# A change to a kernel

A Trainium2 kernel in raw Bass. Each change is traced through the code before it is run; then its result is given, and at the end why.

## The inputs

From the reference program:

~~~python
kernel_name = 'mk_gnn_resnorm_d4_gnn_r32_2a4489'
~~~

The reference program's inputs, by name, type and shape:

~~~text
x: float32 [3125, 64]
src: int32 [103125]
dst: int32 [103125]
edge_attr_64: float32 [103125, 64]
edge_type_8: int32 [103125]
edge_weight1: float32 [103125, 1]
L0_gnn_weight: float32 [8, 64, 64]
L0_gnn_h_bias: float32 [64]
L0_gnn_loop_weight: float32 [64, 64]
L1_gnn_W: float32 [64, 64]
L1_gnn_b: float32 [64]
L1_gnn_gamma: float32 [64]
L1_gnn_beta: float32 [64]
L3_gnn_W1: float32 [64, 64]
L3_gnn_b1: float32 [64]
L3_gnn_W2: float32 [64, 64]
L3_gnn_b2: float32 [64]
L3_gnn_linear_coef: float32 [64, 1]
~~~

## The kernel

This version passes the check below. Parts that the changes do not touch are left out, as marked.

~~~python
import concourse.bass as bass
from concourse import mybir
N = 3125
F = 64
E = 103125
R = 8
P = 128
NT = -(-N // P)
TAIL = N - (NT - 1) * P
J = 15
BE = P * J
NB = -(-E // BE)
assert NB % 2 == 0
LAST = E - BE
REPEATED = ((NB - 1) * BE - LAST) // J
# ... lines 16 to 19 left out
PAIRS = [(0, 1, 2), (3, 4, 5), (6, 7)]
TRIO = 3
TRIOS = J // TRIO
# ... lines 23 to 28 stand in the diff
ALU = mybir.AluOpType
ACT = mybir.ActivationFunctionType
AX = mybir.AxisListType.X
GNN0, GNN1, GNN2, GNN3 = range(4)
def build(nc, A, out):
    def sb(name, shape, dt=F32):
        return nc.alloc_sbuf_tensor(name, list(shape), dt)
    def sem(name):
        return nc.alloc_semaphore(name)
    table = [nc.dram_tensor("table_typed", (N * R, F), F32, kind="Internal").ap(),
# ... lines 39 to 45 stand in the diff
    iota_row = sb("iota_row", [P, P])
    iota_tile = sb("iota_tile", [P, NT])
    row_no = sb("row_no", [P, 1])
    ident = sb("ident", [P, P])
    ones = sb("ones", [P, P])
    zero_mat = sb("zero_mat", [P, P])
    src_i = sb("src_i", [P, NB * J], I32)
    dst_i = sb("dst_i", [P, NB * J], I32)
    type_i = sb("type_i", [P, NB * J], I32)
    typed_i = sb("typed_i", [P, NB * J], I32)
# ... lines 56 to 64 left out
    earlier = sb("earlier", [P, NB * J])
    inside = earlier
    scat_i = sb("scat_i", [P, NB * J], I32)
    first_f = sb("first_f", [1, NB])
    first = sb("first", [P, NB])
    win_i = sb("win_i", [P, NB], I32)
    win_t = sb("win_t", [P, NB], I32)
    win_lo = sb("win_lo", [P, NB])
# ... lines 73 to 79 stand in the diff
    xc = sb("xc", [P, NT, F])
    tmp = sb("tmp", [P, NT, F])
    agg = sb("agg", [P, NT, W1])
    seed = sb("seed", [P, NT, W1])
    stat = sb("stat", [P, NT])
# ... lines 85 to 92 stand in the diff
    g_bias = sb("g_bias", [P, F])
    gamma = sb("gamma", [P, F])
    beta = sb("beta", [P, F])
# ... lines 96 to 98 left out
    mlp_b2 = sb("mlp_b2", [P, F])
    coef = sb("coef", [P, F])
    idx = sb("idx", [P, 2, J], I32)
# ... lines 102 to 104 left out
    far_idx = sb("far_idx", [P, 2, J], I32)
    attn = sb("attn", [P, 2, J])
    weighted = sb("weighted", [P, J, W1])
    ends_row = [sb(f"ends_row{s}", [4, BE], BF16) for s in range(2)]
    take_src = sb("take_src", [4, P], BF16)
# ... lines 110 to 124 stand in the diff
    spread = [sb(f"spread{s}", [P, SLOT_ROWS, W1]) for s in range(2)]
    spread_hot = sb("spread_hot", [P, 2, P])
# ... lines 127 to 133 stand in the diff
    far_x = [halves[0][:, s * J * F:(s + 1) * J * F].rearrange("p (j f) -> p j f", f=F) for s in range(2)]
    parts = [a[:, 0:3 * J * W1 // 2 + 1].bitcast(BF16)[:, 0:3 * J * W1].rearrange("p (k j f) -> p k j f", k=3, f=W1)
             for a in (halves[1], seed[:, :, :].rearrange("p t f -> p (t f)"))]
# ... lines 137 to 141 left out
    sums = [nc.alloc_psum_tensor(f"sums{g}", [P, 512], F32) for g in range(4)]
    bank_t = nc.alloc_psum_tensor("bank_t", [P, 512], F32)
    bank_h = nc.alloc_psum_tensor("bank_h", [P, 512], F32)
    wide = [nc.alloc_psum_tensor(f"wide{g}", [P, 512], F32) for g in range(2)]
    part = [bank_t[:, 384:384 + W1], bank_h[:, 384:384 + W1]]
    degs = wide[0][:, 0:NT]
    src_in, dst_in, x_in, wts_in, w_in = sem("src_in"), sem("dst_in"), sem("x_in"), sem("wts_in"), sem("w_in")
# ... lines 149 to 168 stand in the diff
    out_done = sem("out_done")
    src_hot_ready = sem("src_hot_ready")
# ... lines 171 to 173 left out
    ends_loaded = sem("ends_loaded")
    ends_cast = sem("ends_cast")
    ends_out = sem("ends_out")
    cleared = sem("cleared")
    landed = [sem("landed0"), sem("landed1")]
    scatter_ready = sem("scatter_ready")
    pool_seen = sem("pool_seen")
# ... lines 181 to 183 left out
    parts_out = sem("parts_out")
    final_in = sem("final_in")
    class Sems:
        def __init__(self, way):
            self.rows_in = [sem(f"{way}_rows_in{s}") for s in range(2)]
            self.idx_staged = sem(f"{way}_idx_staged")
# ... lines 190 to 192 left out
    class SumSems(Sems):
        def __init__(self, way):
            super().__init__(way)
            self.main_done = sem(f"{way}_main_done")
# ... lines 197 to 200 left out
    class AttendSems(Sems):
        def __init__(self, way):
            super().__init__(way)
            self.windowed = True
            self.win_in = [sem(f"{way}_win_in{s}") for s in range(2)]
# ... lines 206 to 223 left out
    near, far, attend = SumSems("near"), SumSems("far"), AttendSems("attend")
# ... lines 225 to 228 left out
    def casts_of(S):
        return TRIOS if S is near or not S.windowed else 2 * TRIOS
    finals = [t[:, :, :] for t in spread]
    for big in (*whole, *halves):
# ... lines 233 to 238 stand in the diff
                body(i, False)
            body(NB // 2 - 1, True)
        else:
            with eng.Fori(0, NB // 2) as i:
                body(i, False)
# ... lines 244 to 255 left out
    with nc.Block() as block:
        @block.sync
        def _(sp):
            flat_w = A["edge_weight1"].rearrange("e o -> (e o)")
            for t, a, s in ((src_i, A["src"], src_in), (type_i, A["edge_type_8"], src_in),
                            (dst_i, A["dst"], dst_in)):
                sp.dma_start(t[:, 0:(NB - 1) * J].rearrange("p (b j) -> p b j", j=J), edges(a)).then_inc(s, 16)
                sp.dma_start(t[:, (NB - 1) * J:], a[LAST:E].rearrange("(p j) -> p j", j=J)).then_inc(s, 16)
# ... lines 264 to 284 stand in the diff
                    sp.dma_start(ends_row[s][:, :], ends[:, bass.ds(2 * i + s, 1), :].rearrange("r b e -> r (b e)"))\
# ... lines 286 to 305 stand in the diff
                def body(i, last):
                    load(i, 0, i * (2 * BE))
# ... lines 308 to 320 stand in the diff
            sp.wait_ge(out_done, 32)
        @block.gpsimd
        def _(pool):
            pool.iota(iota_row[:, :], pattern=[[1, P]], base=0, channel_multiplier=0,
                      allow_small_or_imprecise_dtypes=True).then_inc(consts, 1)
            pool.iota(iota_tile[:, :], pattern=[[1, NT]], base=0, channel_multiplier=0,
                      allow_small_or_imprecise_dtypes=True).then_inc(consts, 1)
# ... lines 328 to 378 stand in the diff
                if layer == GNN0:
                    pool.wait_ge(flag_ready, 1)
                pool.wait_ge(near.main_done, SLOTS + (layer + 1) * NB)
                far_way(pool, lambda: gathers(layer, far, layer * NB))
# ... lines 383 to 398 stand in the diff
                            in_offset=bass.IndirectOffsetOnAxis(ap=far_idx[:, s, j:j + 1], axis=0)).then_inc(S.rows_in[s], 16)
# ... lines 400 to 408 stand in the diff
                            pool.sem_inc(pool_seen, 1)
                            if q == 0 and not last:
                                fetch(s, v + 2)
                            pool.wait_ge(landed[n % 2], i * (16 * TRIO * TRIOS) + 16 * TRIO * (n // 2 + 1))
                            pool.sem_inc(pool_seen, 1)
                            if q == 1:
                                pool.sem_inc(S.blocks_in, 1)
                            for k in range(TRIO):
                                j = q * TRIO + k
                                pool.indirect_dma_start(
                                    out=scattered[n % 2][k][:, :],
                                    out_offset=bass.IndirectOffsetOnAxis(ap=idx[:, s, j:j + 1], axis=0),
                                    in_=rows[s][:, j, :], in_offset=None, compute_op=ALU.add).then_inc(landed[n % 2], 16)
                pool.sem_inc(S.blocks_in, 1)
                fetch(0, 0)
                fetch(1, 1)
# ... lines 425 to 431 stand in the diff
            act.dma_start(x[:, 0:NT - 1, :], A["x"][0:(NT - 1) * P, :].rearrange("(t p) f -> p t f", p=P))\
# ... lines 433 to 443 stand in the diff
            for h in range(2):
                q = slice(h * F, (h + 1) * F)
                act.dma_start(mlp1[q, q], A["L3_gnn_W1"]).then_inc(wts_in, 16)
                act.dma_start(mlp2[q, q], A["L3_gnn_W2"]).then_inc(wts_in, 16)
                act.dma_start(mlp_b1[q, :], A["L3_gnn_b1"].rearrange("(f o) -> f o", o=1)).then_inc(wts_in, 16)
            def copy_transposed(base):
# ... lines 450 to 471 stand in the diff
                def transposed(v, u):
                    n = len(PAIRS[u]) * P
                    act.wait_ge(S.t_ready, 3 * v + u + 1)
                    act.activation(eaT[u][:, 0:n], bank_t[:, 0:n], ACT.Copy).then_inc(S.t_copied, 1)
# ... lines 476 to 481 left out
                def weighted_part(v, s, k):
                    act.wait_ge(S.part_ready, 2 * v + k + 1)
                    act.activation(parts[s][:, k, :, :], weighted[:, :, :], ACT.Copy).then_inc(S.part_cast, 1)
                def body(i, last):
                    for s in range(2):
                        v = 2 * i + s
                        ahead = not (last and s == 1)
                        if ahead:
                            transposed(v + 1, 0)
                            hidden(v + 1, 0)
                        act.wait_ge(S.logit_ready, v + 1)
                        act.activation(attn[:, s, :], logit[:, s, :], ACT.Exp).then_inc(S.attn_ready, 1)
                        if ahead:
                            transposed(v + 1, 1)
                        weighted_part(v, s, 0)
                        if ahead:
                            hidden(v + 1, 1)
                            transposed(v + 1, 2)
                        weighted_part(v, s, 1)
# ... lines 501 to 506 stand in the diff
                                           sums[2 + (s + q) % 2][:, 0:TRIO * W1].rearrange("p (j f) -> p j f", f=W1),
                                           ACT.Copy).then_inc(S.seen_copied, 1)
                for u in range(len(PAIRS)):
# ... lines 510 to 520 stand in the diff
        @block.tensor
        def _(pe):
            pe.sem_inc(near.main_done, SLOTS)
            pe.sem_inc(near.merged, SLOTS)
            pe.sem_inc(far.merged, FAR_SLOTS)
            pe.sem_inc(src_hot_used, SLOTS)
            pe.sem_inc(attend.unit_done, SLOTS * len(PAIRS))
            pe.sem_inc(near.broadcast, SLOTS * TRIOS)
            def transpose_nodes(base):
                for g in range(-(-NT // 4)):
                    if g >= 2:
                        pe.wait_ge(tr_copied, base + g - 1)
                    for k in range(min(4, NT - 4 * g)):
                        last = pe.transpose((bank_t, bank_h)[g % 2][0:F, k * P:(k + 1) * P], x[:, 4 * g + k, :], ident[:, :])
                    last.then_inc(tr_done, 1)
            def start_sums(lhsT):
                for g, (t0, t1) in enumerate(BANK_TILES):
                    for t in range(t0, t1):
                        lhs, rhs = lhsT(t)
                        pe.matmul(sums[g][:, (t - t0) * W1:(t - t0 + 1) * W1], lhs, rhs,
                                  start=(t == t0), stop=True, skip_group_check=True)
            def merge(slot, done):
                for g, (t0, t1) in enumerate(BANK_TILES):
                    last = pe.matmul(sums[g][:, 0:(t1 - t0) * W1], spread_hot[:, slot, :],
                                     spread[slot][:, t0:t1, :].rearrange("p t f -> p (t f)"),
                                     start=False, stop=True, skip_group_check=True)
                last.then_inc(done, 1)
            def unit_transpose(S, v, k, s, u):
# ... lines 549 to 551 left out
                for c, q in enumerate(PAIRS[u]):
                    at = min(2 * q, J - 2) * F
                    last = pe.transpose(bank_t[:, c * P:(c + 1) * P], ea[s][:, at:at + P], ident[:, :])
                last.then_inc(S.t_ready, 1)
# ... lines 556 to 562 left out
            def unit_out(S, v, u):
# ... lines 564 to 566 left out
                for c, q in enumerate(PAIRS[u]):
                    at = min(2 * q, J - 2) * F
                    last = pe.matmul(wide[at // 512][:, at % 512:at % 512 + P], hidT[u][:, c * P:(c + 1) * P],
# ... lines 570 to 581 left out
                def body(i, last):
                    for s in range(2):
                        v = 2 * i + s
                        if layer == GNN1:
                            pe.wait_ge(src_hot_ready, v + 1)
                            for j in range(J):
                                mm = pe.matmul(degs, src_hot[s][:, j, :], src_tile[s][:, j, :],
                                               start=False, stop=True, skip_group_check=True)
                            mm.then_inc(src_hot_used, 1)
                        pe.wait_ge(S.hot_ready, v0 + v + 1)
                        pe.wait_ge(S.rows_in[s], (i + v0 // 2) * (16 * J) + 16 * J)
                        for j in range(J):
                            mm = pe.matmul(part[s], hot[s][:, j, :], rows[s][:, j, :], start=(j == 0), stop=(j == J - 1))
                        mm.then_inc(S.main_done, 1)
                        if layer == GNN0:
                            for n in (0, 1):
                                broadcast(S, v, i, s, n, take_src, wide)
                        pe.wait_ge(S.spread_ready, v0 + v + 1)
                        merge(s, S.merged)
                        if layer == GNN0:
                            for n in range(2, TRIOS):
                                broadcast(S, v, i, s, n, take_src, wide)
                blocks(pe, body, False)
            def far_blocks(v0):
                def body(i, last):
                    for s in range(2):
                        for j in range(J):
                            pe.wait_ge(far.spread_ready, (v0 + 2 * i + s) * J + j + 1)
                            merge((s + j) % 2, far.merged)
                blocks(pe, body, False)
            def attend_blocks(S):
# ... lines 613 to 630 left out
                def sum_same(v, s, after):
                    pe.wait_ge(S.weighted, v + 1)
                    pe.wait_ge(S.compared, after + SLOTS)
                    for q in range(TRIOS):
                        pe.wait_ge(S.seen_copied, v * TRIOS + q + 1)
                        for k in range(TRIO):
                            j = q * TRIO + k
                            for p in range(3):
                                mm = pe.matmul(sums[2 + (s + q) % 2][:, k * W1:(k + 1) * W1], src_same[s][:, j, :],
                                               parts[s][:, p, j, :], start=(p == 0), stop=(p == 2))
                        mm.then_inc(S.seen, 1)
                def body(i, last):
                    for s in range(2):
# ... lines 644 to 650 left out
                        def src(*trios):
                            for q in trios:
                                cast(v, i, s, of_dst + q)
                        def dst(*trios):
# ... lines 655 to 681 left out
                pe.sem_inc(S.broadcast, SLOTS * casts_of(S))
# ... lines 683 to 686 left out
                for n in range(of_dst):
                    cast(0, 0, 0, n)
# ... lines 689 to 708 stand in the diff
            transpose_nodes(-(-NT // 4))
            pe.wait_ge(tr_copied, 2 * -(-NT // 4))
            for g in range(-(-NT // 4)):
# ... lines 712 to 718 stand in the diff
            pe.matmul(degs, zero_mat[:, :], iota_tile[:, :], start=True, stop=True, skip_group_check=True)
            start_sums(lambda t: (ident[:, :], seed[:, t, :]))
            near_blocks(GNN1, NB)
# ... lines 722 to 729 left out
        def _(dve):
            steps = [0]
            def step(ins):
                steps[0] += 1
                ins.then_inc(dve_step, 1)
                dve.wait_ge(dve_step, steps[0])
# ... lines 736 to 740 left out
            def inverse_root(a):
                roots[0] += 1
                step(dve.reciprocal(a[:, :], a[:, :]))
                dve.sem_inc(root_in, 1)
# ... lines 745 to 754 left out
            def read_sums(layer, all_near):
                dve.wait_ge(near.merged, SLOTS + all_near)
                far_way(dve, lambda: far_blocks(layer, layer * NB))
                for g, (t0, t1) in enumerate(BANK_TILES):
                    last = dve.tensor_copy(agg[:, t0:t1, :], sums[g][:, 0:(t1 - t0) * W1].rearrange("p (t f) -> p t f", f=W1))
# ... lines 760 to 836 left out
            def near_blocks(layer, v0):
# ... lines 838 to 844 left out
                def body(i, last):
                    for s in range(2):
# ... lines 847 to 859 left out
                        dve.tensor_tensor(spread[s][:, 0:NT, :], part[s].unsqueeze(1).to_broadcast([P, NT, W1]),
                                          win_mask[:, bass.ds(v, 1), :].rearrange("p b t -> p (b t)").unsqueeze(2)
                                          .to_broadcast([P, NT, W1]), ALU.mult).then_inc(S.spread_ready, 1)
                        if layer == GNN0:
                            for n in range(TRIOS):
                                dve.wait_ge(S.broadcast, TRIOS * (v + SLOTS) + n + 1)
                                for k in range(TRIO):
                                    c = v * J + n * TRIO + k
                                    mm = dve.scalar_tensor_tensor(
                                        same[s][:, n * TRIO + k, :], bank_of(wide, s, n, S)[:, k * P:(k + 1) * P], src_f[:, bass.ds(c, 1)],
                                        before[:, :], ALU.is_equal, ALU.mult, accum_out=earlier[:, bass.ds(c, 1)])
                                mm.then_inc(S.compared, 1)
                one_hots(0, 0)
                blocks(dve, body, True)
            def far_blocks(layer, v0):
                S = far
                def body(i, last):
                    for s in range(2):
                        v = 2 * i + s
                        dve.wait_ge(S.rows_in[s], (i + v0 // 2) * (16 * J) + 16 * J)
                        for j in range(J):
                            q = (s + j) % 2
                            g = (v0 + v) * J + j
                            dve.wait_ge(S.merged, g + FAR_SLOTS - 1)
                            dve.tensor_scalar(far_mask[:, q, :], iota_tile[:, :], far_hi[:, bass.ds(v * J + j, 1)],
                                              None, ALU.is_equal).then_inc(S.mask_done, 1)
                            one_hot(spread_hot[:, q, :], iota_row[:, :], far_lo[:, bass.ds(v * J + j, 1)],
                                    edge_scale(layer, s, j, v * J + j))
                            dve.wait_ge(S.mask_done, g + 1)
                            dve.tensor_tensor(spread[q][:, 0:NT, :],
                                              rows[s][:, j, :].unsqueeze(1).to_broadcast([P, NT, W1]),
                                              far_mask[:, q, :].unsqueeze(2).to_broadcast([P, NT, W1]), ALU.mult)\
                               .then_inc(S.spread_ready, 1)
                blocks(dve, body, False)
                dve.wait_ge(S.merged, FAR_SLOTS + (v0 + NB) * J)
            dve.sem_inc(attend.msg_done, 1)
            dve.sem_inc(attend.mlp_copied, 1)
            dve.sem_inc(attend.t_copied, 1)
            dve.sem_inc(attend.seen_copied, SLOTS)
            for S in (near, attend):
                dve.sem_inc(S.compared, SLOTS)
            dve.sem_inc(prod_used, 2)
# ... lines 902 to 906 left out
            dve.memset(spread[0][:, :, :], 0.0).then_inc(cleared, 1)
            for s in range(2):
                dve.memset(rows[s][:, :, F:W1], 1.0)
                dve.memset(msg[s][:, :, F:W1], 1.0)
# ... lines 911 to 940 stand in the diff
                                   dst_i[:, :].rearrange("p (b j) -> p b j", j=J), per_block, ALU.subtract))
# ... lines 942 to 948 stand in the diff
                                   win_hi[:, :].unsqueeze(2).to_broadcast([P, NB, NT]), ALU.is_equal))
            step(dve.tensor_scalar(inside[:, :], rel[:, :], 0.0, None, ALU.is_ge))
            step(dve.tensor_scalar(outside[:, :], rel[:, :], float(WINDOW), None, ALU.is_lt))
            step(dve.tensor_tensor(inside[:, :], inside[:, :], outside[:, :], ALU.mult))
            step(dve.tensor_scalar(outside[:, :], inside[:, :], -1.0, 1.0, ALU.mult, ALU.add))
# ... lines 954 to 959 stand in the diff
            step(dve.memset(rel[0:REPEATED, (NB - 1) * J:], -1.0))
            step(dve.tensor_single_scalar(tmp_i[:, :], dst_i[:, :], P - 1, ALU.bitwise_and))
# ... lines 962 to 969 left out
            step(dve.tensor_single_scalar(tmp_i[:, :], src_i[:, :], 7, ALU.arith_shift_right))
            step(dve.tensor_copy(src_hi[:, :], tmp_i[:, :]))
            step(dve.tensor_copy(src_f[:, :], src_i[:, :]))
# ... lines 973 to 982 stand in the diff
            layer_norm(tmp[:, :, :], x[:, :, :])
            dve.sem_inc(x_ready, 1)
            step(dve.tensor_scalar(stat[:, :], agg[:, :, F], 1.0, None, ALU.add))
# ... lines 986 to 997 left out
            dve.sem_inc(scatter_ready, 1)
            step(dve.memset(seed[:, :, F:W1], 1.0))
            for g in range(-(-NT // 4)):
                n = min(4, NT - 4 * g)
                dve.wait_ge(prod_done, NT + g + 1)
                dve.tensor_tensor(seed[:, 4 * g:4 * g + n, 0:F], wide[g % 2][:, 0:n * F].rearrange("p (t f) -> p t f", f=F),
                                  dinv[:, 4 * g:4 * g + n].unsqueeze(2).to_broadcast([P, n, F]), ALU.mult)\
                   .then_inc(prod_used, 1)
            dve.wait_ge(prod_used, 2 + NT + -(-NT // 4))
            dve.sem_inc(table_ready, 1)
            dve.sem_inc(seed_ready, 1)
# ... lines 1009 to 1016 left out
            dve.sem_inc(gelu_in, 1)
# ... lines 1018 to 1024 left out
            dve.sem_inc(table_ready, 1)
            dve.sem_inc(seed_ready, 1)
# ... lines 1027 to 1033 left out
            dve.sem_inc(table_ready, 1)
            dve.sem_inc(seed_ready, 1)
            dve.wait_ge(hi_ready, 1)
            step(dve.tensor_tensor(tmp[:, :, :], x[:, :, :], x_parts[:, :, 0, :], ALU.subtract))
            dve.sem_inc(rest_ready, 1)
            dve.wait_ge(mid_ready, 1)
# ... lines 1040 to 1046 stand in the diff
                step(dve.tensor_tensor(finals[k - 1][:, 0:NT, :], finals[k - 1][:, 0:NT, :], finals[k][:, 0:NT, :], ALU.add))
            step(dve.tensor_tensor(finals[0][:, 0:NT, :], finals[0][:, 0:NT, :], finals[2][:, 0:NT, :], ALU.add))
            step(dve.tensor_tensor(agg[:, :, :], finals[0][:, 0:NT, :], finals[4][:, 0:NT, :], ALU.add))
# ... lines 1050 to 1057 left out
            dve.sem_inc(table_ready, 1)
# ... lines 1059 to 1061 left out
def kernel(**inputs):
# ... lines 1063 to 1066 left out
    arrays, A = {}, {}
    for name in INPUTS:
        a = np.ascontiguousarray(inputs[name])
        arrays["in_" + name] = a
        A[name] = nc.dram_tensor("in_" + name, a.shape, mybir.dt.from_np(a.dtype), kind="ExternalInput").ap()
# ... lines 1072 to 1075 left out
~~~

## The check

Each version is built for the chip and then run in the instruction-level simulator with its race detector on. The run must end, and the outputs must be finite and agree with the reference within bounds. A version can fail by a data race, a semaphore race, a deadlock, NaN or inf, wrong values, a read of memory that it has not written, or a refusal by the build. The simulator fills memory that was never written with NaN and refuses most reads of bytes that still belong to an earlier tile. The race detector takes semaphore waits and drains, with what follows from them, as order. Queue order serves between TensorE's matmuls and transposes, except in the row-tile case below; on another engine it does not order a compute instruction's write after an earlier compute instruction's read, whatever the distance. It also counts as data races, when nothing orders them, two engines on one PSUM bank and 32-partition quadrant, reads included; two matmuls from different row tiles of one tiling mode into one bank and quadrant; and two Pool instructions in which different Q7 cores both read or both write the same 16 partitions, the cores being counted from each operand's start partition. A wait on an engine's compute instruction covers its earlier compute instructions. Most reads of SBUF or PSUM bytes last written under another tensor's name are refused, padding included.

## Change 1, to the kernel above

~~~diff
--- before.py
+++ after.py
@@ -23,6 +23,8 @@
 assert TRIOS % 2 == 1
 SLOT_ROWS = NT + 1
 EPS = 1e-5
+STAGE_TILES = 3
+STAGES = -(-NT // STAGE_TILES)
 F32 = mybir.dt.float32
 BF16 = mybir.dt.bfloat16
 I32 = mybir.dt.int32
@@ -39,7 +41,8 @@
              nc.dram_tensor("table_gcn", (N, F), F32, kind="Internal").ap(),
              nc.dram_tensor("table_sym", (N, F), F32, kind="Internal").ap(),
              nc.dram_tensor("table_attn", (N, F), F32, kind="Internal").ap()]
-    table_parts = nc.dram_tensor("table_parts", (N, 3 * F), BF16, kind="Internal").ap()
+    table_parts = nc.dram_tensor("table_parts", ((NT + 1) * P, 3 * F), BF16,
+                                 kind="Internal").ap()
     scattered = [[nc.dram_tensor(f"scattered{g}_{k}", (P * SLOT_ROWS, W1), F32, kind="Internal").ap()
                   for k in range(TRIO)] for g in range(2)]
     ends = nc.dram_tensor("ends", (4, NB, BE), BF16, kind="Internal").ap()
@@ -73,7 +76,6 @@
     win_hi = sb("win_hi", [P, NB])
     win_mask = sb("win_mask", [P, NB, NT])
     win_f = sb("win_f", [P, NB])
-    win_row = sb("win_row", [P, NB], I32)
     any_col = sb("any_col", [P, 1])
     any_i = sb("any_i", [1, 1], I32)
     x = sb("x", [P, NT, F])
@@ -85,8 +87,7 @@
     stat2 = sb("stat2", [P, NT])
     dinv = sb("dinv", [P, NT])
     deg_out = sb("deg_out", [P, NT])
-    stage = sb("stage", [P, 2, R * F])
-    w_types = sb("w_types", [F, R, F])
+    w_types = sb("w_types", [F + 1, R, F])
     w_loop = sb("w_loop", [F, W1])
     w_gcn = sb("w_gcn", [F, F])
     h_bias = sb("h_bias", [P, F])
@@ -110,15 +111,13 @@
     take_dst = sb("take_dst", [4, P], BF16)
     before = sb("before", [P, P])
     win_x = [sb(f"win_x{s}", [P, 3 * F], BF16) for s in range(2)]
-    win_idx = sb("win_idx", [P, 2], I32)
     whole = [h[:, :, :].rearrange("p j e -> p (j e)") for h in hot]
-    ends_i, last_i = (whole[0][r, :].bitcast(I32) for r in (slice(0, NB - 1), slice(64, 65)))
-    ends_f, last_f = ends_i.bitcast(F32), last_i.bitcast(F32)
-    ends_a, last_a = (whole[1][r, 0:BE // 2].bitcast(BF16) for r in (slice(0, NB - 1), slice(64, 65)))
-    ends_b, last_b = (whole[1][r, BE // 2:BE].bitcast(BF16) for r in (slice(0, NB - 1), slice(64, 65)))
+    ends_i = whole[0][0:NB, :].bitcast(I32)
+    ends_ab = [whole[1][0:NB, k * BE // 2:(k + 1) * BE // 2].bitcast(BF16) for k in range(2)]
     logit = sb("logit", [P, 2, J])
     prod = sb("prod", [P, J, F])
     mlp_out = [sb(f"mlp_out{s}", [P, J, F]) for s in range(2)]
+    repeated = [m[0:1, :, :].rearrange("p j f -> p (j f)").bitcast(BF16)[:, 0:REPEATED * J] for m in mlp_out]
     ea = [sb(f"ea{s}", [P, J * F]) for s in range(2)]
     eaT = [sb(f"eaT{u}", [P, 3 * P]) for u in range(3)]
     hidT = [sb(f"hidT{u}", [P, 3 * P]) for u in range(3)]
@@ -127,7 +126,8 @@
     far_mask = sb("far_mask", [P, 2, NT])
     shared = sb("shared", [P, 2 * J * P])
     halves = [shared[:, s * J * P:(s + 1) * J * P] for s in range(2)]
-    xT = shared[0:F, 0:NT * P]
+    xT = shared[0:F + 1, 0:NT * P]
+    stage = [a[:, :, :].rearrange("p t f -> p (t f)")[:, 0:STAGE_TILES * R * F] for a in (tmp, agg, seed, xc, spread[1])]
     x_parts = shared[:, 0:NT * 3 * F // 2].bitcast(BF16).rearrange("p (t k f) -> p t k f", k=3, f=F)
     dst_hot = [halves[0][:, s * J * P // 2:(s + 1) * J * P // 2].bitcast(BF16).rearrange("p (j e) -> p j e", e=P)
                for s in range(2)]
@@ -149,20 +149,21 @@
     consts = sem("consts")
     zeroed = sem("zeroed")
     dve_step = sem("dve_step")
-    pool_copied = sem("pool_copied")
     first_cast = sem("first_cast")
     first_bc = sem("first_bc")
     any_sum = sem("any_sum")
     any_col_ready = sem("any_col_ready")
     flag_ready = sem("flag_ready")
-    prep_ready = sem("prep_ready")
     idx0_ready = sem("idx0_ready")
     x_ready = sem("x_ready")
     tr_done = sem("tr_done")
     tr_copied = sem("tr_copied")
     prod_done = sem("prod_done")
     prod_used = sem("prod_used")
-    stage_out = [sem("stage_out0"), sem("stage_out1")]
+    staged = sem("staged")
+    stage_out = [sem(f"stage_out{g}") for g in range(len(stage))]
+    types_in = sem("types_in")
+    bias_ready = sem("bias_ready")
     seed_ready = sem("seed_ready")
     table_ready = sem("table_ready")
     table_out = sem("table_out")
@@ -233,6 +234,8 @@
         finals.append(big[:, 0:SLOT_ROWS * W1].rearrange("p (t f) -> p t f", f=W1))
     def edges(a):
         return a[0:(NB - 1) * BE].rearrange("(b p j) -> p b j", p=P, j=J)
+    def index_of(layer):
+        return typed_i if layer == GNN0 else src_i
     def blocks(eng, body, peel):
         if peel:
             with eng.Fori(0, NB // 2 - 1) as i:
@@ -264,21 +267,16 @@
             sp.dma_start(weight[:, 0:(NB - 1) * J].rearrange("p (b j) -> p b j", j=J), edges(flat_w))\
               .then_inc(w_in, 16)
             sp.dma_start(weight[:, (NB - 1) * J:], flat_w[LAST:E].rearrange("(p j) -> p j", j=J)).then_inc(w_in, 16)
-            for r, name in ((0, "src"), (2, "dst")):
-                if r:
-                    sp.wait_ge(ends_cast, 8)
-                sp.dma_start(ends_i[:, :], A[name][0:(NB - 1) * BE].rearrange("(b e) -> b e", e=BE)).then_inc(ends_loaded, 16)
-                sp.dma_start(last_i[:, :], A[name][LAST:E].rearrange("(o e) -> o e", o=1)).then_inc(ends_loaded, 16)
-                sp.wait_ge(ends_cast, 8 * (r // 2) + 8)
-                for k, (most, last) in enumerate(((ends_a, last_a), (ends_b, last_b))):
-                    sp.dma_start(ends[r + k, 0:NB - 1, :], most[:, :]).then_inc(ends_out, 16)
-                    sp.dma_start(ends[r + k, NB - 1:NB, :], last[:, :]).then_inc(ends_out, 16)
-            for t in range(NT):
-                n = P if t < NT - 1 else TAIL
-                sp.wait_ge(table_ready, t + 1)
-                sp.dma_start(table[GNN0][t * P * R:(t * P + n) * R, :].rearrange("(p r) f -> p (r f)", r=R),
-                             stage[0:n, t % 2, :]).then_inc(stage_out[t % 2], 16)
-            sp.wait_ge(ends_out, 16 * 8)
+            for g in range(STAGES):
+                t0, t1 = g * STAGE_TILES, min(NT, (g + 1) * STAGE_TILES)
+                n = P if t1 < NT else TAIL
+                assert n == P or t1 - t0 == 1
+                sp.wait_ge(staged, t1)
+                sp.dma_start(table[GNN0][t0 * P * R:(t0 * P + (t1 - t0 - 1) * P + n) * R, :]
+                             .rearrange("(t p r) f -> p t (r f)", p=n, r=R),
+                             stage[g % len(stage)][0:n, 0:(t1 - t0) * R * F].rearrange("p (t q) -> p t q", q=R * F))\
+                  .then_inc(stage_out[g % len(stage)], 16)
+            sp.wait_ge(ends_out, 16 * 12)
             def ends_load(i, last):
                 for s in range(2):
                     sp.wait_ge(near.broadcast, TRIOS * (2 * i + s) + TRIOS)
@@ -286,20 +284,24 @@
                       .then_inc(near.ends_in[s], 16)
             blocks(sp, ends_load, False)
             for layer, source in ((GNN1, seed), (GNN2, seed), (GNN3, x)):
-                sp.wait_ge(table_ready, NT + layer)
+                sp.wait_ge(table_ready, layer)
                 sp.dma_start(table[layer][0:(NT - 1) * P, :].rearrange("(t p) f -> p t f", p=P),
                              source[:, 0:NT - 1, 0:F]).then_inc(table_out, 16)
                 sp.dma_start(table[layer][(NT - 1) * P:N, :], source[0:TAIL, NT - 1, 0:F]).then_inc(table_out, 16)
             sp.wait_ge(parts_ready, 1)
             sp.dma_start(table_parts[0:(NT - 1) * P, :].rearrange("(t p) f -> p t f", p=P),
                          x_parts[:, 0:NT - 1, :, :].rearrange("p t k f -> p t (k f)")).then_inc(parts_out, 16)
-            sp.dma_start(table_parts[(NT - 1) * P:N, :],
-                         x_parts[0:TAIL, NT - 1, :, :].rearrange("p k f -> p (k f)")).then_inc(parts_out, 16)
+            for t in (NT - 1, NT):
+                sp.dma_start(table_parts[t * P:(t + 1) * P, :],
+                             x_parts[:, NT - 1, :, :].rearrange("p k f -> p (k f)")).then_inc(parts_out, 16)
             def attributes(S):
                 def load(i, s, start):
                     sp.wait_ge(S.broadcast, casts_of(S) * (2 * i + s) + casts_of(S))
                     sp.dma_start(ends_row[s][:, :], ends[:, bass.ds(2 * i + s, 1), :].rearrange("r b e -> r (b e)"))\
                       .then_inc(S.ends_in[s], 16)
+                    if S.windowed:
+                        first_node = sp.value_load(win_i[0:1, bass.ds(2 * i + s, 1)], min_val=0, max_val=N - 1)
+                        sp.dma_start(win_x[s][:, :], table_parts[bass.ds(first_node, P), :]).then_inc(S.win_in[s], 16)
                     sp.wait_ge(S.unit_done, 3 * (2 * i + s) + 3)
                     sp.dma_start(ea[s][:, :], A["edge_attr_64"][bass.ds(start, BE), :]
                                  .rearrange("(p j) f -> p (j f)", j=J)).then_inc(S.ea_in[s], 16)
@@ -308,13 +310,14 @@
                     load(i, 1, LAST if last else i * (2 * BE) + BE)
                 blocks(sp, body, True)
             sp.wait_ge(flag_ready, 1)
+            sp.wait_ge(parts_out, 48)
             attend_way(sp, attributes)
             for g in range(2):
                 sp.wait_ge(landed[g], 16 * TRIO * (1 + NB * TRIOS // 2))
                 for k in range(TRIO):
                     sp.dma_start(finals[g * TRIO + k].rearrange("p t f -> p (t f)"),
                                  scattered[g][k].rearrange("(p t) f -> p (t f)", p=P)).then_inc(final_in, 16)
-            sp.wait_ge(table_ready, NT + 4)
+            sp.wait_ge(table_ready, 4)
             sp.dma_start(out[0:(NT - 1) * P, :].rearrange("(t p) f -> p t f", p=P), x[:, 0:NT - 1, :])\
               .then_inc(out_done, 16)
             sp.dma_start(out[(NT - 1) * P:N, :], x[0:TAIL, NT - 1, :]).then_inc(out_done, 16)
@@ -328,51 +331,46 @@
             pool.iota(row_no[:, :], pattern=[[0, 1]], base=0, channel_multiplier=1,
                       allow_small_or_imprecise_dtypes=True).then_inc(consts, 1)
             def gathers(layer, S, v0):
-                index = typed_i if layer == GNN0 else src_i
                 def body(i, last):
                     for s in range(2):
                         v = 2 * i + s
                         if S is near:
-                            pool.wait_ge(S.main_done, v0 + v + 1)
+                            pool.wait_ge(S.idx_staged, v0 + v + 1)
+                            pool.sem_inc(pool_seen, 1)
                         else:
                             pool.wait_ge(S.merged, (v0 + v) * J + J)
-                        pool.tensor_copy(idx[:, s, :], index[:, bass.ds(v * J, J)]).then_inc(S.idx_staged, 1)
-                        pool.wait_ge(S.idx_staged, 1)
-                        pool.sem_clear(S.idx_staged)
+                            pool.tensor_copy(idx[:, s, :], index_of(layer)[:, bass.ds(v * J, J)]).then_inc(S.idx_staged, 1)
+                            pool.wait_ge(S.idx_staged, 1)
+                            pool.sem_clear(S.idx_staged)
                         for j in range(J):
                             pool.indirect_dma_start(
                                 out=rows[s][:, j, 0:F], out_offset=None, in_=table[layer][:, :],
                                 in_offset=bass.IndirectOffsetOnAxis(ap=idx[:, s, j:j + 1], axis=0),
                             ).then_inc(S.rows_in[s], 16)
                 blocks(pool, body, False)
-            pool.wait_ge(consts, 3)
-            for n in range(2):
-                pool.wait_ge(ends_loaded, 32 * (n + 1))
+            for n, name in enumerate(("src", "dst")):
                 if n:
-                    pool.wait_ge(ends_out, 16 * 4)
-                at = 8 * n
-                for i_, f_, a_, b_ in ((ends_i, ends_f, ends_a, ends_b), (last_i, last_f, last_a, last_b)):
-                    pool.tensor_copy(f_[:, :], i_[:, :]).then_inc(ends_cast, 1)
-                    pool.wait_ge(ends_cast, at + 1)
-                    pool.tensor_copy(a_[:, :], f_[:, :]).then_inc(ends_cast, 1)
-                    pool.wait_ge(ends_cast, at + 2)
-                    pool.tensor_tensor(b_[:, :], f_[:, :], a_[:, :], ALU.subtract).then_inc(ends_cast, 1)
-                    pool.wait_ge(ends_cast, at + 3)
-                    at += 3
-                pool.memset(last_a[:, 0:REPEATED * J], -1.0).then_inc(ends_cast, 1)
-                pool.wait_ge(ends_cast, at + 1)
-                pool.memset(last_b[:, 0:REPEATED * J], 0.0).then_inc(ends_cast, 1)
-                pool.wait_ge(ends_cast, at + 2)
-            pool.wait_ge(cleared, 1)
-            for g in range(2):
-                for k in range(TRIO):
-                    pool.dma_start(scattered[g][k].rearrange("(p t) f -> p (t f)", p=P),
-                                   spread[0][:, :, :].rearrange("p t f -> p (t f)")).then_inc(landed[g], 16)
+                    pool.wait_ge(ends_cast, 1)
+                pool.dma_start(ends_i[0:NB - 1, :], A[name][0:(NB - 1) * BE].rearrange("(b e) -> b e", e=BE))\
+                    .then_inc(ends_loaded, 16)
+                pool.dma_start(ends_i[NB - 1:NB, :], A[name][LAST:E].rearrange("(o e) -> o e", o=1)).then_inc(ends_loaded, 16)
+                if n == 0:
+                    pool.wait_ge(cleared, 1)
+                    for g in range(2):
+                        for k in range(TRIO):
+                            pool.dma_start(scattered[g][k].rearrange("(p t) f -> p (t f)", p=P),
+                                           spread[0][:, :, :].rearrange("p t f -> p (t f)")).then_inc(landed[g], 16)
+                pool.wait_ge(ends_cast, n + 1)
+                for k in range(2):
+                    row = ends[2 * n + k]
+                    pool.dma_start(row[0:NB - 1, :], ends_ab[k][0:NB - 1, :]).then_inc(ends_out, 16)
+                    pool.dma_start(row[NB - 1:NB, REPEATED * J:], ends_ab[k][NB - 1:NB, REPEATED * J:]).then_inc(ends_out, 16)
+                    pool.dma_start(row[NB - 1:NB, 0:REPEATED * J], repeated[k]).then_inc(ends_out, 16)
             pool.wait_ge(idx0_ready, 1)
             for layer in range(3):
                 if layer == GNN0:
-                    pool.wait_ge(stage_out[0], 16 * ((NT + 1) // 2))
-                    pool.wait_ge(stage_out[1], 16 * (NT // 2))
+                    for g in range(len(stage)):
+                        pool.wait_ge(stage_out[g], 16 * (1 + (STAGES - 1 - g) // len(stage)))
                 else:
                     pool.wait_ge(table_out, 32 * layer)
                 gathers(layer, near, layer * NB)
@@ -383,16 +381,10 @@
             def scatters(S):
                 def fetch(s, v):
                     if S.windowed:
-                        pool.tensor_copy(win_idx[:, s:s + 1], win_row[:, bass.ds(v, 1)]).then_inc(S.idx_staged, 1)
-                    else:
-                        pool.tensor_copy(far_idx[:, s, :], dst_i[:, bass.ds(v * J, J)]).then_inc(S.idx_staged, 1)
+                        return
+                    pool.tensor_copy(far_idx[:, s, :], dst_i[:, bass.ds(v * J, J)]).then_inc(S.idx_staged, 1)
                     pool.wait_ge(S.idx_staged, 1)
                     pool.sem_clear(S.idx_staged)
-                    if S.windowed:
-                        pool.indirect_dma_start(
-                            out=win_x[s][:, :], out_offset=None, in_=table_parts[:, :],
-                            in_offset=bass.IndirectOffsetOnAxis(ap=win_idx[:, s:s + 1], axis=0)).then_inc(S.win_in[s], 16)
-                        return
                     for j in range(J):
                         pool.indirect_dma_start(
                             out=far_x[s][:, j, :], out_offset=None, in_=table[GNN3][:, :],
@@ -400,9 +392,6 @@
                 def body(i, last):
                     for s in range(2):
                         v = 2 * i + s
-                        pool.tensor_copy(idx[:, s, :], scat_i[:, bass.ds(v * J, J)]).then_inc(S.idx_staged, 1)
-                        pool.wait_ge(S.idx_staged, 1)
-                        pool.sem_clear(S.idx_staged)
                         for q in range(TRIOS):
                             n = s * TRIOS + q
                             pool.wait_ge(S.seen_copied, v * TRIOS + q + 1 + SLOTS)
@@ -425,7 +414,7 @@
                 blocks(pool, body, True)
             pool.wait_ge(scatter_ready, 1)
             pool.wait_ge(table_out, 32 * GNN3)
-            pool.wait_ge(parts_out, 32)
+            pool.wait_ge(parts_out, 48)
             attend_way(pool, scatters)
         @block.scalar
         def _(act):
@@ -433,11 +422,11 @@
                .then_inc(x_in, 16)
             act.wait_ge(zeroed, 1)
             act.dma_start(x[0:TAIL, NT - 1, :], A["x"][(NT - 1) * P:N, :]).then_inc(x_in, 16)
-            act.dma_start(w_types[:, :, :], A["L0_gnn_weight"].rearrange("r i o -> i r o")).then_inc(wts_in, 16)
-            act.dma_start(w_loop[:, 0:F], A["L0_gnn_loop_weight"]).then_inc(wts_in, 16)
+            act.dma_start(w_types[0:F, :, :], A["L0_gnn_weight"].rearrange("r i o -> i r o")).then_inc(types_in, 16)
+            act.dma_start(h_bias[:, :], A["L0_gnn_h_bias"].partition_broadcast(P)).then_inc(types_in, 16)
+            act.dma_start(w_loop[:, 0:F], A["L0_gnn_loop_weight"]).then_inc(types_in, 16)
             act.dma_start(w_gcn[:, :], A["L1_gnn_W"]).then_inc(wts_in, 16)
-            for t, name in ((h_bias, "L0_gnn_h_bias"), (g_bias, "L1_gnn_b"), (gamma, "L1_gnn_gamma"),
-                            (beta, "L1_gnn_beta"), (mlp_b2, "L3_gnn_b2")):
+            for t, name in ((g_bias, "L1_gnn_b"), (gamma, "L1_gnn_gamma"), (beta, "L1_gnn_beta"), (mlp_b2, "L3_gnn_b2")):
                 act.dma_start(t[:, :], A[name].partition_broadcast(P)).then_inc(wts_in, 16)
             act.dma_start(coef[:, :], A["L3_gnn_linear_coef"].rearrange("f o -> (f o)").partition_broadcast(P))\
                .then_inc(wts_in, 16)
@@ -450,22 +439,41 @@
                 for g in range(-(-NT // 4)):
                     n = min(4, NT - 4 * g) * P
                     act.wait_ge(tr_done, base + g + 1)
-                    act.activation(xT[:, 4 * g * P:4 * g * P + n], (bank_t, bank_h)[g % 2][0:F, 0:n], ACT.Copy)\
+                    act.activation(xT[0:F, 4 * g * P:4 * g * P + n], (bank_t, bank_h)[g % 2][0:F, 0:n], ACT.Copy)\
                        .then_inc(tr_copied, 1)
             roots = [0]
             def root(a):
                 roots[0] += 1
                 act.wait_ge(root_in, roots[0])
                 act.activation(a[:, :], a[:, :], ACT.Sqrt).then_inc(root_done, 1)
+            def stage_idx(layer):
+                def body(i, last):
+                    for s in range(2):
+                        v = 2 * i + s
+                        act.wait_ge(near.main_done, layer * NB + v + 1)
+                        act.activation(idx[:, s, :], index_of(layer)[:, bass.ds(v * J, J)], ACT.Copy).then_inc(near.idx_staged, 1)
+                blocks(act, body, False)
             copy_transposed(0)
+            for t in range(NT):
+                g = t // STAGE_TILES
+                act.wait_ge(prod_done, t + 1)
+                if t % STAGE_TILES == 0 and g >= len(stage):
+                    act.wait_ge(stage_out[g % len(stage)], 16 * (g // len(stage)))
+                act.activation(stage[g % len(stage)][:, t % STAGE_TILES * R * F:(t % STAGE_TILES + 1) * R * F],
+                               wide[t % 2][:, :], ACT.Copy).then_inc(staged, 1)
+                act.sem_inc(prod_used, 1)
+            act.wait_ge(idx0_ready, 1)
+            stage_idx(GNN0)
             root(stat2)
             copy_transposed(-(-NT // 4))
             root(dinv)
+            stage_idx(GNN1)
             root(stat2)
             act.wait_ge(gelu_in, 1)
             act.activation(xc[:, :, :], tmp[:, :, :], ACT.Gelu).then_inc(gelu_done, 1)
             root(stat2)
             root(stat)
+            stage_idx(GNN2)
             root(stat)
             root(stat2)
             def mlp(S):
@@ -501,6 +509,7 @@
                         if ahead:
                             hidden(v + 1, 2)
                         act.wait_ge(S.blocks_in, v + 1)
+                        act.activation(idx[:, s, :], scat_i[:, bass.ds(v * J, J)], ACT.Copy)
                         for q in range(TRIOS):
                             act.wait_ge(S.seen, v * TRIOS + q + 1)
                             act.activation(rows[s][:, q * TRIO:(q + 1) * TRIO, :],
@@ -510,11 +519,11 @@
                     transposed(0, u)
                     hidden(0, u)
                 blocks(act, body, True)
-            act.wait_ge(table_ready, NT + GNN3)
+            act.wait_ge(table_ready, GNN3)
             act.activation(x_parts[:, :, 0, :], x[:, :, :], ACT.Copy).then_inc(hi_ready, 1)
             act.wait_ge(rest_ready, 1)
             act.activation(x_parts[:, :, 1, :], tmp[:, :, :], ACT.Copy).then_inc(mid_ready, 1)
-            act.wait_ge(wts_in, 16 * 15)
+            act.wait_ge(wts_in, 16 * 12)
             act.wait_ge(flag_ready, 1)
             attend_way(act, mlp)
             root(stat2)
@@ -689,20 +698,23 @@
                 for q in range(TRIOS):
                     take(0, 0, 0, q)
                 blocks(pe, body, True)
+            pe.wait_ge(x_in, 32)
             pe.wait_ge(x_ready, 1)
             transpose_nodes(0)
-            pe.wait_ge(wts_in, 16 * 15)
+            pe.wait_ge(first_cast, 1)
+            pe.matmul(sums[0][:, 0:NB], ones[0:1, :], first_f[0:1, :], start=True, stop=True).then_inc(first_bc, 1)
+            pe.wait_ge(types_in, 48)
+            pe.wait_ge(bias_ready, 1)
             pe.wait_ge(tr_copied, -(-NT // 4))
             for t in range(NT):
                 pe.wait_ge(prod_used, t + 1)
                 pe.matmul(wide[t % 2][:, :], xT[:, t * P:(t + 1) * P], w_types[:, :, :].rearrange("i r o -> i (r o)"),
                           start=True, stop=True).then_inc(prod_done, 1)
-            start_sums(lambda t: (xT[:, t * P:(t + 1) * P], w_loop[:, :]))
-            pe.wait_ge(first_cast, 1)
-            pe.matmul(wide[0][:, 0:NB], ones[0:1, :], first_f[0:1, :], start=True, stop=True).then_inc(first_bc, 1)
             pe.wait_ge(any_col_ready, 1)
-            pe.matmul(wide[1][0:1, 0:1], any_col[:, 0:1], ones[:, 0:1], start=True, stop=True).then_inc(any_sum, 1)
+            pe.matmul(sums[1][0:1, 0:1], any_col[:, 0:1], ones[:, 0:1], start=True, stop=True).then_inc(any_sum, 1)
             pe.wait_ge(flag_ready, 1)
+            start_sums(lambda t: (xT[0:F, t * P:(t + 1) * P], w_loop[:, :]))
+            pe.wait_ge(prod_used, 2 + NT)
             near_blocks(GNN0, 0)
             far_way(pe, lambda: far_blocks(0))
             pe.wait_ge(x_ready, 2)
@@ -712,7 +724,7 @@
                 pe.wait_ge(prod_used, NT + g + 1)
                 for k in range(min(4, NT - 4 * g)):
                     t = 4 * g + k
-                    mm = pe.matmul(wide[g % 2][:, k * F:(k + 1) * F], xT[:, t * P:(t + 1) * P], w_gcn[:, :],
+                    mm = pe.matmul(wide[g % 2][:, k * F:(k + 1) * F], xT[0:F, t * P:(t + 1) * P], w_gcn[:, :],
                                    start=True, stop=True)
                 mm.then_inc(prod_done, 1)
             pe.wait_ge(seed_ready, 1)
@@ -911,30 +923,30 @@
             step(dve.memset(ones[:, :], 1.0))
             dve.wait_ge(consts, 3)
             step(dve.tensor_scalar(ident[:, :], iota_row[:, :], row_no[:, 0:1], None, ALU.is_equal))
+            dve.sem_inc(x_ready, 1)
+            dve.memset(xT[F:F + 1, :], 1.0)
+            dve.memset(repeated[0], -1.0)
+            step(dve.memset(repeated[1], 0.0))
             step(dve.tensor_scalar(before[:, :], iota_row[:, :], row_no[:, 0:1], None, ALU.is_lt))
             step(dve.tensor_scalar(take_dst[:, :], ones[0:4, :], row_no[0:4, 0:1], 2.0, ALU.mult, ALU.is_ge))
             step(dve.tensor_scalar(take_src[:, :], ones[0:4, :], row_no[0:4, 0:1], 2.0, ALU.mult, ALU.is_lt))
             dve.wait_ge(src_in, 64)
             step(dve.tensor_scalar(tmp_i[:, :], src_i[:, :], float(R), None, ALU.mult))
             dve.tensor_tensor(typed_i[:, :], tmp_i[:, :], type_i[:, :], ALU.add).then_inc(idx0_ready, 1)
-            dve.wait_ge(x_in, 32)
-            dve.wait_ge(idx0_ready, 1)
-            dve.sem_inc(x_ready, 1)
-            dve.wait_ge(wts_in, 16 * 15)
-            for t in range(NT):
-                dve.wait_ge(prod_done, t + 1)
-                if t >= 2:
-                    dve.wait_ge(stage_out[t % 2], 16 * (t // 2))
-                dve.tensor_tensor(stage[:, t % 2, :].rearrange("p (r f) -> p r f", f=F),
-                                  wide[t % 2][:, :].rearrange("p (r f) -> p r f", f=F),
-                                  h_bias[:, :].unsqueeze(1).to_broadcast([P, R, F]), ALU.add).then_inc(prod_used, 1)
-                dve.wait_ge(prod_used, t + 3)
-                dve.sem_inc(table_ready, 1)
+            dve.wait_ge(types_in, 48)
+            dve.tensor_copy(w_types[F:F + 1, :, :], h_bias[F:F + 1, :].unsqueeze(1).to_broadcast([1, R, F])).then_inc(bias_ready, 1)
+            def cast_ends(n):
+                dve.wait_ge(ends_loaded, 32 * (n + 1))
+                if n:
+                    dve.wait_ge(ends_out, 16 * 6 * n)
+                step(dve.tensor_copy(ends_ab[0], ends_i))
+                dve.tensor_tensor(ends_ab[1], ends_i, ends_ab[0], ALU.subtract).then_inc(ends_cast, 1)
             dve.wait_ge(dst_in, 32)
             step(dve.tensor_copy(first_f[0:1, :], dst_i[0:1, :].rearrange("p (b j) -> p b j", j=J)[:, :, 0]))
             dve.sem_inc(first_cast, 1)
+            cast_ends(0)
             dve.wait_ge(first_bc, 1)
-            step(dve.tensor_copy(first[:, :], wide[0][:, 0:NB]))
+            step(dve.tensor_copy(first[:, :], sums[0][:, 0:NB]))
             step(dve.tensor_scalar(win_i[:, :], first[:, :], row_no[:, 0:1], None, ALU.add))
             per_block = first[:, :].unsqueeze(2).to_broadcast([P, NB, J])
             step(dve.tensor_tensor(rel[:, :].rearrange("p (b j) -> p b j", j=J),
@@ -942,7 +954,6 @@
             step(dve.tensor_single_scalar(win_t[:, :], win_i[:, :], P - 1, ALU.bitwise_and))
             step(dve.tensor_copy(win_lo[:, :], win_t[:, :]))
             step(dve.tensor_copy(win_f[:, :], win_i[:, :]))
-            step(dve.tensor_scalar(win_row[:, :], win_i[:, :], float(N - 1), None, ALU.min))
             step(dve.tensor_single_scalar(win_t[:, :], win_i[:, :], 7, ALU.arith_shift_right))
             step(dve.tensor_copy(win_hi[:, :], win_t[:, :]))
             step(dve.tensor_tensor(win_mask[:, :, :], iota_tile[:, :].unsqueeze(1).to_broadcast([P, NB, NT]),
@@ -954,6 +965,7 @@
             step(dve.memset(outside[0:REPEATED, (NB - 1) * J:], 0.0))
             step(dve.tensor_reduce(any_col[:, :], outside[:, :], axis=AX, op=ALU.add))
             dve.sem_inc(any_col_ready, 1)
+            cast_ends(1)
             step(dve.tensor_scalar(rel[:, :], rel[:, :], 1.0, None, ALU.add))
             step(dve.tensor_tensor(rel[:, :], rel[:, :], inside[:, :], ALU.mult))
             step(dve.tensor_scalar(rel[:, :], rel[:, :], -1.0, None, ALU.add))
@@ -973,10 +985,10 @@
             step(dve.memset(src_f[0:REPEATED, (NB - 1) * J:], -1.0))
             step(dve.memset(src_hi[0:REPEATED, (NB - 1) * J:], -1.0))
             dve.wait_ge(any_sum, 1)
-            step(dve.tensor_copy(any_i[0:1, :], wide[1][0:1, 0:1]))
+            step(dve.tensor_copy(any_i[0:1, :], sums[1][0:1, 0:1]))
             dve.sem_inc(flag_ready, 1)
             dve.wait_ge(w_in, 32)
-            dve.wait_ge(ends_out, 16 * 8)
+            dve.wait_ge(ends_out, 16 * 12)
             near_blocks(GNN0, 0)
             read_sums(GNN0, NB)
             step(dve.tensor_tensor(tmp[:, :, :], x[:, :, :], agg[:, :, 0:F], ALU.add))
@@ -1040,7 +1052,7 @@
             step(dve.tensor_tensor(x_parts[:, :, 2, :], tmp[:, :, :], x_parts[:, :, 1, :], ALU.subtract))
             dve.sem_inc(parts_ready, 1)
             dve.wait_ge(table_out, 64)
-            dve.wait_ge(parts_out, 32)
+            dve.wait_ge(parts_out, 48)
             attend_way(dve, attend_blocks)
             dve.wait_ge(final_in, 16 * 2 * TRIO)
             for k in (1, 3, 5):
~~~

### Trace

1. The hunks, in order.
 - Constants: `STAGE_TILES` = 3 and `STAGES` = 9.
 - `table_parts` grows to 26*128 rows. `win_row`, `win_idx` and the old `stage` go. `w_types` gains row 64.
 - `ends_i`/`ends_ab` are new views of `hot`, `repeated` views `mlp_out`, and `xT` gains row 64. `stage` becomes views of `tmp, agg, seed, xc, spread[1]`.
 - Semaphores: `staged`, five `stage_out`, `types_in`, `bias_ready`; `pool_copied` and `prep_ready` are removed.
 - SP: table stores by three tiles, no ends casting, window loads by `value_load`, `parts_out` 48.
 - Pool: near gathers wait `idx_staged`; ends loads and stores move here; attend index copies go.
 - ACT: weight DMAs split into `types_in` and `wts_in`, the `wide` to `stage` copy, `stage_idx`, and an attend `idx` copy.
 - PE: new waits, `first_bc` in `sums[0]`, `any_sum` in `sums[1]`, `start_sums` later, `wts_in` wait removed.
 - DVE: bias row, `cast_ends`, stage addition and `wts_in` wait removed.

2. Stage sizes. One stage holds 3*8*64 = 1536 fp32. `tmp` and `xc` have 25*64 = 1600, `agg` and `seed` 25*65 = 1625, `spread[1]` 26*65 = 1690. Stage 8 holds tile 24 alone with n = 53, so the assert holds. Slot 0 is reused at g = 5 after `stage_out[0]` >= 16. The Pool waits ask for 32 on slots 0 to 3 and 16 on slot 4, which is 9 stores. DVE's first write of `spread[1]` depends on `part[1]`, thus on gathers issued after those waits. This closes.

3. Bias through row 64. `dve.memset(xT[F:F + 1, :], 1.0)` is followed by a stepped memset, and `bias_ready` comes later on DVE, so PE's wait covers both the ones row and the copied bias row. ACT writes only `xT[0:F, ...]`. A K of 65 starting at partition 0 with 512 fp32 output columns fits one bank, and start partition 64 is a quadrant start. This closes.

4. Does PE overwrite `wide` while ACT reads it? ACT's lines are `act.activation(stage[...], wide[t % 2][:, :], ACT.Copy).then_inc(staged, 1)` and then the separate `act.sem_inc(prod_used, 1)`. DVE primes `prod_used` with 2. PE's tile t waits for t+1: tiles 0 and 1 pass on the priming, and tile 2 needs 3, the bare increment after copy 0. Tile 12 needs 13, the increment after copy 10; tile 24 needs 25, after copy 22. No wait on `staged` stands between the copy and the bare increment, and PE never waits on `staged`. The Trainium skill's PSUM page says a sequencer-only increment can fire when the preceding engine instruction has only been dispatched. On that rule matmul t+2 and copy t share bank `wide[t % 2]` unordered. The removed DVE form attached `prod_used` to the reading instruction itself. If the builder gives `sem_inc` completion semantics this suspicion would fall, so it stays strong but not alone decisive.

5. Other uses of PSUM here. `first_bc` writes `sums[0]` and DVE reads it after that semaphore. `any_sum` writes `sums[1]`; DVE reads it in a step and then raises `flag_ready`. `start_sums` follows `pe.wait_ge(flag_ready, 1)`. These close.

6. Weight completion counts. Before, `wts_in` had w_types, w_loop, w_gcn (3), five biases, coef and six MLP loads: 15. Now `types_in` has 3, matching 48, and `wts_in` has w_gcn, four biases, coef and six: 12, matching `16 * 12`. The counts agree, but who waits? PE lost `pe.wait_ge(wts_in, 16 * 15)` and DVE lost `dve.wait_ge(wts_in, 16 * 15)`. Both received `types_in` 48 instead. The only printed wait on `wts_in` is ACT's, just before `attend_way(act, mlp)`.

7. Does anything order `w_gcn` for PE? The load is `act.dma_start(w_gcn[:, :], A["L1_gnn_W"]).then_inc(wts_in, 16)`. The read is `pe.matmul(wide[g % 2]..., xT[0:F, ...], w_gcn[:, :], ...)` in the second transpose section, behind `x_ready` 2, `tr_copied` 14 and `prod_used` NT+g+1. At g = 0 that is 26, at g = 3 it is 29, and at the last, g = 6, it is 32. None of these comes from the `w_gcn` DMA. ACT issuing that DMA earlier gives issue order only, and the skill's DMA page says that completion is not FIFO per issuing engine, so `types_in` reaching 48 proves nothing about a DMA counted on `wts_in`. Unprinted lines kept by the diff cannot use the new total unless they already waited at 192 or less in the passing version, where the 240 waits made such a wait needless. The printed lines leave this write and read unordered. `g_bias`, `gamma` and `beta` on DVE lose their early wait in the same way, though their reading lines are left out.

8. Near index staging. ACT waits `near.main_done` >= layer*NB+v+1, with 2 primed. At v = 2 it needs block 0 done; at v = 30, block 28; at v = 53, block 51. It then writes `idx[:, s, :]`, and Pool waits `idx_staged` >= v0+v+1, which is no longer cleared for near. Far uses its own semaphore. Values below 25000 are exact in fp32. `root(dinv)` and the later roots hold ACT behind DVE's read of the previous layer. This closes.

9. Attend index copy. The `idx` activation has no increment, yet the next ACT activation's `seen_copied` is waited on by Pool, covering it. For reuse, ACT waits `blocks_in` >= v+1. For v = 2, Pool's increment at block 1, q = 1 follows the waits `landed[1]` >= 144 at n = 5 and `landed[0]` >= 192 at n = 6. These cover n = 1, 3 and n = 0, 2, 4, all of block 0. This closes.

10. Ends path. Each pass loads two DMAs and stores six. `cast_ends(1)` waits for loads 64 and stores 96, and Pool reloads only after `ends_cast` 1. REPEATED is 555/15 = 37, so 555 bf16 come from `repeated`. `hot` is reused by DVE only after `ends_out` 192. No cycle is visible: `cast_ends(0)` needs only Pool loads that are issued without waits.

11. Window loads. The largest start is 3124, ending at 3252 of 3328 rows, all of which the three `parts_out` DMAs write. `win_x` reuse waits on all casts of block v-2; the PE body placing `take` against them is left out, so no finding rests here.

12. Ranking. The bare `prod_used` increment is met first, at PE tile 2. The missing `wts_in` wait before the `w_gcn` matmuls is independent of how `sem_inc` behaves. Neither needs wrong numbers in the simulation, since the weights probably land long before use, so detection of unordered accesses is the expected failure.

Verdict before the run: it fails with a data race (chance of passing: 6 in 100).

### Result

The version failed with a data race.

~~~text
PsumBankConflict: PSUM bank conflict (core 0): PE WRITE(wide0) and the earlier Activation READ(wide0) both use PSUM bank 6, partitions 0-31, and nothing orders them: the earlier instruction is Activation instruction #25 and engine PE is only synchronized with Activation instructions through #24.
Prior Instruction I-2017 : ACT Activation wait:S[prod_done]>=1 out=[dt.float32@tmp_set:[[1600, 128], [1, 512]]] in=[dt.float32@wide0_set:[[512, 128], [1, 512]], 0, 1, 0] func=ActivationFunctionType.Copy  update:S[staged]++1
Current Instruction I-2730 :  PE Matmult wait:S[prod_used]>=3 out=[dt.float32@wide0_set:[[512, 128], [1, 512]]] in=[dt.float32@w_types_set:[[512, 65], [1, 512]], dt.float32@shared_set+256:[[3840, 65], [1, 128]]] start_tensor_calc=True stop_tensor_calc=True tile_size=(128, 128) tile_position=(0, 0)  update:S[prod_done]++1
~~~

## Trying a fix

Step 4 found this: Activation instruction #25 updates only `staged`, while Matmult I-2730 passes `prod_used` >= 3 on the bare increment, covering Activation only through #24. The copy must complete before that increment. Step 7's unguarded weight reads need `wts_in` waits on PE and DVE.

~~~diff
--- before.py
+++ after.py
@@ -462,4 +462,5 @@
                 act.activation(stage[g % len(stage)][:, t % STAGE_TILES * R * F:(t % STAGE_TILES + 1) * R * F],
                                wide[t % 2][:, :], ACT.Copy).then_inc(staged, 1)
+                act.wait_ge(staged, t + 1)
                 act.sem_inc(prod_used, 1)
             act.wait_ge(idx0_ready, 1)
@@ -721,4 +722,5 @@
             transpose_nodes(-(-NT // 4))
             pe.wait_ge(tr_copied, 2 * -(-NT // 4))
+            pe.wait_ge(wts_in, 16 * 12)
             for g in range(-(-NT // 4)):
                 pe.wait_ge(prod_used, NT + g + 1)
@@ -989,4 +991,5 @@
             dve.sem_inc(flag_ready, 1)
             dve.wait_ge(w_in, 32)
+            dve.wait_ge(wts_in, 16 * 12)
             dve.wait_ge(ends_out, 16 * 12)
             near_blocks(GNN0, 0)
~~~

Copy t raises `staged` to t + 1 on completion, so each `prod_used` increment now follows the read of `wide[t % 2]`. ACT issues all twelve `wts_in` loads before its first copy, so the waits for 192 cannot close a cycle. The remaining risk is a second fault in the reworked index staging, the window loads or the stage views, some of whose readers are left out. Chance of passing: 77 in 100.

The patched version passed the check.

The pass confirms the order on `wide`: `prod_used` now rises after the copy has completed. It cures that fault (not run on a chip), but ACT gives up queueing the next copy behind an unfinished one. Attaching `prod_used` to the copy, with SP's wait moved from `staged` to `prod_used` and recounted for the priming of 2, should also serve. The `wts_in` hunks were not tested alone; DVE's readers are left out, and its wait already orders PE through `x_ready` 2, making PE's extra.

## Why change 1 failed

The rule comes from the message and from the Trainium skill's PSUM page: a bank read must have finished before another engine writes that bank and quadrant, and the writer must learn it from an increment that follows the read's completion, not only its dispatch. Before the change, DVE's `tensor_tensor` out of `wide` itself carried `.then_inc(prod_used, 1)`.

A chip would be exposed to harm: an overlap there raises `PSUM_COLLISION` and can spoil the read (not run).

The trace in hindsight. The forecast of a data race was right, and step 4 decided it. Its doubt, "If the builder gives `sem_inc` completion semantics", is settled against such semantics.

Step 1 is false where it says "no ends casting" of SP: SP lost the ends loads and stores, and the casting was Pool's, now DVE's. Its "attend index copies go" is too wide: Pool keeps the `far_idx` copy when `S.windowed` is false. These counts hold when redone: 15 against 12 weight loads, 26 to 32 on `prod_used`, REPEATED 37.

Step 7's unordered `w_gcn` read was not run to a message. The patched version adds `wts_in` waits on PE and DVE, so its pass does not show whether that fault alone would have been reported. Step 8's closing on the roots rests on left-out lines, and step 12's "probably land long before use" is a guess.

To carry over. When an evacuating copy moves to another engine, check that the semaphore releasing the PSUM bank rises only after the copy's completion, for instance attached to the copy, or raised behind a wait for it or on a drain, and recheck each wait that left with the old code.
